# Ordering of the attention-value matmuls against the per-tile normalisation in a gated cross-attention and MoE kernel

A Trainium2 kernel in raw Bass, reviewed for correctness before it was run.

## The reference

~~~python
import numpy as np
import jax
import jax.numpy as jnp
def _softmax(x, axis=-1):
    return jax.nn.softmax(x, axis=axis)
def _gelu(x):
    return jax.nn.gelu(x, approximate=True)
def _silu(x):
    return jax.nn.silu(x)
def _sigmoid(x):
    return jax.nn.sigmoid(x)
def _layernorm(x, axis=-1, eps=1e-05):
    m = jnp.mean(x, axis=axis, keepdims=True)
    v = jnp.var(x, axis=axis, keepdims=True)
    return (x - m) / jnp.sqrt(v + eps)
def _scatter_add(tgt, idx, src, axis=0):
    return tgt.at[idx].add(src)
def _segment_sum(src, seg, n):
    return jax.ops.segment_sum(src, seg, n)
kernel_name = 'mk_flamingo_gated_d1_seqx_r8_662c69'
def setup_inputs(seed: int=0):
    np.random.seed(seed)
    _w = jnp.asarray
    def _rec_inputs():
        import jax
        import jax.numpy as jnp
        _rk = jax.random.key(seed)
        x = 7.22e-05 + 1 * jax.random.normal(jax.random.fold_in(_rk, 1), (16, 128, 256), jnp.float32)
        _lenS = 128 - jax.random.randint(jax.random.fold_in(_rk, 7), (16,), 0, max(1, 128 // 4) + 1, jnp.int32)
        _lenS2 = 128 - jax.random.randint(jax.random.fold_in(_rk, 8), (16,), 0, max(1, 128 // 4) + 1, jnp.int32)
        _ctx_2048P = jax.random.normal(jax.random.fold_in(_rk, 11), (16, 16, 256), jnp.float32)
        _ctx_2048c = jax.random.dirichlet(jax.random.fold_in(_rk, 511), 0.3 * jnp.ones((16,), jnp.float32), (16, 128))
        _ctx_2048t = jnp.einsum('bsk,bkd->bsd', _ctx_2048c, _ctx_2048P)
        _ctx_2048t = _ctx_2048t * jax.lax.rsqrt(jnp.mean(jnp.square(_ctx_2048t)) + 1e-12) * 0.953939
        ctx_2048 = -0.000514642 + 1.00011 * (_ctx_2048t + 0.3 * jax.random.normal(jax.random.fold_in(_rk, 611), (16, 128, 256), jnp.float32))
        _g = jax.random.normal(jax.random.fold_in(_rk, 9001), (2, 1), jnp.float32)
        _g = jnp.sign(_g) * jnp.maximum(jnp.abs(_g), 1.0) + (_g == 0) * 1.0
        g_xattn = _g[0]
        g_ffn = _g[1]
        return (x, ctx_2048, g_xattn, g_ffn)
    x, ctx_2048, g_xattn, g_ffn = _rec_inputs()
    def _L0_xattn_setup():
        import jax, jax.numpy as jnp
        import numpy as np
        D_MODEL = 256
        NUM_HEADS = 16
        HEAD_DIM = D_MODEL // NUM_HEADS
        def _fq_sym(x, axis):
            s = jnp.max(jnp.abs(x), axis=axis, keepdims=True) / 127.0
            s = jnp.maximum(s, 1e-08)
            q = jnp.clip(jnp.round(x / s), -127.0, 127.0) * s
            return x + jax.lax.stop_gradient(q - x)
        def _fq_unsigned(x, axis):
            s = jnp.max(x, axis=axis, keepdims=True) / 255.0
            s = jnp.maximum(s, 1e-08)
            q = jnp.clip(jnp.round(x / s), 0.0, 255.0) * s
            return x + jax.lax.stop_gradient(q - x)
        key = jax.random.key(seed)
        ks = jax.random.split(key, 8)
        B, N, M, C = (2, 256, 64, D_MODEL)
        return {'x': jax.random.normal(ks[0], (B, N, C), jnp.float32), 'cond': jax.random.normal(ks[1], (B, M, C), jnp.float32), 'Wq': jax.random.normal(ks[2], (C, C), jnp.float32) * 0.02, 'bq': jnp.zeros((C,), jnp.float32), 'Wkv': jax.random.normal(ks[3], (C, 2 * C), jnp.float32) * 0.02, 'bkv': jnp.zeros((2 * C,), jnp.float32), 'Wp': jax.random.normal(ks[4], (C, C), jnp.float32) * 0.02, 'bp': jnp.zeros((C,), jnp.float32)}
    _L0_xattn_all = _L0_xattn_setup()
    _L0_xattn_in = {k: v for k, v in _L0_xattn_all.items() if k in ('Wq', 'bq', 'Wkv', 'bkv', 'Wp', 'bp')}
    del _L0_xattn_all
    def _L0_ffn_setup():
        import jax, jax.numpy as jnp
        import numpy as np
        B, S, D = (2, 256, 256)
        I = 128
        E = 32
        K = 4
        NS = 1
        ALPHA = 7.0
        def _clamped_swiglu(x, wg, wu, wd):
            g = jnp.clip(x @ wg.T, -ALPHA, ALPHA)
            u = jnp.clip(x @ wu.T, -ALPHA, ALPHA)
            return jax.nn.silu(g) * u @ wd.T
        key = jax.random.key(seed)
        ks = jax.random.split(key, 9)
        s = 0.02
        return {'hidden': jax.random.normal(ks[0], (B, S, D), jnp.float32), 'router_w': jax.random.normal(ks[1], (E, D), jnp.float32) * s, 'expert_bias': jax.random.normal(ks[2], (E,), jnp.float32) * s, 'gate_w': jax.random.normal(ks[3], (E, I, D), jnp.float32) * s, 'up_w': jax.random.normal(ks[4], (E, I, D), jnp.float32) * s, 'down_w': jax.random.normal(ks[5], (E, D, I), jnp.float32) * s, 'shared_gate_w': jax.random.normal(ks[6], (NS * I, D), jnp.float32) * s, 'shared_up_w': jax.random.normal(ks[7], (NS * I, D), jnp.float32) * s, 'shared_down_w': jax.random.normal(ks[8], (D, NS * I), jnp.float32) * s}
    _L0_ffn_all = _L0_ffn_setup()
    _L0_ffn_in = {k: v for k, v in _L0_ffn_all.items() if k in ('router_w', 'expert_bias', 'gate_w', 'up_w', 'down_w', 'shared_gate_w', 'shared_up_w', 'shared_down_w')}
    del _L0_ffn_all
    return {'x': x, 'ctx_2048': ctx_2048, 'g_xattn': g_xattn, 'g_ffn': g_ffn, 'L0_xattn_Wq': _L0_xattn_in['Wq'], 'L0_xattn_bq': _L0_xattn_in['bq'], 'L0_xattn_Wkv': _L0_xattn_in['Wkv'], 'L0_xattn_bkv': _L0_xattn_in['bkv'], 'L0_xattn_Wp': _L0_xattn_in['Wp'], 'L0_xattn_bp': _L0_xattn_in['bp'], 'L0_ffn_router_w': _L0_ffn_in['router_w'], 'L0_ffn_expert_bias': _L0_ffn_in['expert_bias'], 'L0_ffn_gate_w': _L0_ffn_in['gate_w'], 'L0_ffn_up_w': _L0_ffn_in['up_w'], 'L0_ffn_down_w': _L0_ffn_in['down_w'], 'L0_ffn_shared_gate_w': _L0_ffn_in['shared_gate_w'], 'L0_ffn_shared_up_w': _L0_ffn_in['shared_up_w'], 'L0_ffn_shared_down_w': _L0_ffn_in['shared_down_w']}
def reference(x, ctx_2048, g_xattn, g_ffn, L0_xattn_Wq, L0_xattn_bq, L0_xattn_Wkv, L0_xattn_bkv, L0_xattn_Wp, L0_xattn_bp, L0_ffn_router_w, L0_ffn_expert_bias, L0_ffn_gate_w, L0_ffn_up_w, L0_ffn_down_w, L0_ffn_shared_gate_w, L0_ffn_shared_up_w, L0_ffn_shared_down_w):
    import jax
    import jax.numpy as jnp
    def _L0_xattn_ref(x, cond, Wq, bq, Wkv, bkv, Wp, bp):
        import jax, jax.numpy as jnp
        import numpy as np
        D_MODEL = 256
        NUM_HEADS = 16
        HEAD_DIM = D_MODEL // NUM_HEADS
        def _fq_sym(x, axis):
            s = jnp.max(jnp.abs(x), axis=axis, keepdims=True) / 127.0
            s = jnp.maximum(s, 1e-08)
            q = jnp.clip(jnp.round(x / s), -127.0, 127.0) * s
            return x + jax.lax.stop_gradient(q - x)
        def _fq_unsigned(x, axis):
            s = jnp.max(x, axis=axis, keepdims=True) / 255.0
            s = jnp.maximum(s, 1e-08)
            q = jnp.clip(jnp.round(x / s), 0.0, 255.0) * s
            return x + jax.lax.stop_gradient(q - x)
        B, N, C = x.shape
        H, hd = (NUM_HEADS, HEAD_DIM)
        q = (x @ Wq + bq).reshape(1, B * N, H, hd)
        kv = (cond @ Wkv + bkv).reshape(1, -1, 2, H, hd)
        k, v = (kv[:, :, 0], kv[:, :, 1])
        scale = 1.0 / np.sqrt(hd).astype(np.float32)
        q = jnp.transpose(q * scale, (0, 2, 1, 3))
        k = jnp.transpose(k, (0, 2, 1, 3))
        v = jnp.transpose(v, (0, 2, 1, 3))
        q = _fq_sym(q, axis=-1)
        k = _fq_sym(k, axis=-1)
        v = _fq_sym(v, axis=2)
        attn = jnp.einsum('bhqd,bhkd->bhqk', q, k)
        attn = jax.nn.softmax(attn.astype(jnp.float32), axis=-1)
        attn = _fq_unsigned(attn, axis=-1)
        out = jnp.einsum('bhqk,bhkd->bhqd', attn, v)
        out = jnp.transpose(out, (0, 2, 1, 3)).reshape(B, N, C)
        return out @ Wp + bp
    def _L0_ffn_ref(hidden, router_w, expert_bias, gate_w, up_w, down_w, shared_gate_w, shared_up_w, shared_down_w):
        import jax, jax.numpy as jnp
        import numpy as np
        B, S, D = (2, 256, 256)
        I = 128
        E = 32
        K = 4
        NS = 1
        ALPHA = 7.0
        def _clamped_swiglu(x, wg, wu, wd):
            g = jnp.clip(x @ wg.T, -ALPHA, ALPHA)
            u = jnp.clip(x @ wu.T, -ALPHA, ALPHA)
            return jax.nn.silu(g) * u @ wd.T
        Bb, Ss, Dd = hidden.shape
        flat = hidden.reshape(-1, Dd)
        T = flat.shape[0]
        logits = flat @ router_w.T
        scores = jnp.sqrt(jax.nn.softplus(logits))
        _, idx = jax.lax.top_k(scores + expert_bias, K)
        topv = jnp.take_along_axis(scores, idx, axis=1)
        topv = topv / (topv.sum(axis=-1, keepdims=True) + 1e-20)
        probs = jnp.zeros((T, E), flat.dtype).at[jnp.arange(T)[:, None], idx].set(topv)
        def body(acc, xs):
            wg, wu, wd, p = xs
            return (acc + p[:, None] * _clamped_swiglu(flat, wg, wu, wd), None)
        out, _ = jax.lax.scan(body, jnp.zeros_like(flat), (gate_w, up_w, down_w, probs.T))
        out = out + _clamped_swiglu(flat, shared_gate_w, shared_up_w, shared_down_w)
        return out.reshape(Bb, Ss, Dd)
    x = x + jnp.tanh(g_xattn[0]) * _L0_xattn_ref(_layernorm(x, axis=-1), ctx_2048, L0_xattn_Wq, L0_xattn_bq, L0_xattn_Wkv, L0_xattn_bkv, L0_xattn_Wp, L0_xattn_bp)
    x = x + jnp.tanh(g_ffn[0]) * _L0_ffn_ref(_layernorm(x, axis=-1), L0_ffn_router_w, L0_ffn_expert_bias, L0_ffn_gate_w, L0_ffn_up_w, L0_ffn_down_w, L0_ffn_shared_gate_w, L0_ffn_shared_up_w, L0_ffn_shared_down_w)
    return x
_drawn_inputs = setup_inputs
def setup_inputs(seed=0):
    import zlib
    import numpy as np
    out = dict(_drawn_inputs(seed))
    spreads = {'L0_xattn_bq': (0.0, 0.8), 'L0_xattn_bkv': (0.0, 0.316), 'L0_xattn_bp': (0.0, 0.1)}
    factors = {'ctx_2048': 5.375,
     'L0_xattn_Wq': 8.0,
     'L0_xattn_Wkv': 5.663,
     'L0_ffn_router_w': 8.0,
     'L0_ffn_expert_bias': 8.0,
     'L0_ffn_gate_w': 8.0,
     'L0_ffn_up_w': 8.0,
     'L0_ffn_down_w': 8.0,
     'L0_ffn_shared_gate_w': 5.138,
     'L0_ffn_shared_up_w': 5.13,
     'L0_ffn_shared_down_w': 5.112}
    for name, (base, spread) in spreads.items():
        noise = np.random.default_rng([zlib.crc32(name.encode()), seed]).standard_normal(out[name].shape)
        drawn = base * np.exp(spread * noise) if base else spread * noise
        out[name] = jnp.asarray(drawn.astype(out[name].dtype))
    for name, factor in factors.items():
        out[name] = (out[name] * factor).astype(out[name].dtype)
    return out
~~~

## The kernel before

This version failed with a data race:

~~~text
PsumBankConflict: PSUM bank conflict (core 0): DVE READ(O_ps) and the earlier PE WRITE(O_ps) both use PSUM bank 7, partitions 0-31, and nothing orders them: the earlier instruction is PE instruction #1042 and engine DVE is only synchronized with PE instructions through #1024. Two engines may not access one 2048-byte PSUM bank within the same 32-partition quadrant at the same time, reads included and whether or not their bytes overlap (here partitions 0-127 on PE and 0-127 on DVE): the bank is one single-ported RAM per partition and the hardware does not arbitrate. On trn2 the NEFF runs to completion and NRT reports TRAINIUM_NC_ERROR_TYPE_PSUM_COLLISION (NRT_EXEC_COMPLETED_WITH_ERR, code 1004), a colliding read can return corrupted data and a colliding Activation or DVE write is mostly dropped; measured for every pairing of a PE write, an Activation read or write and a DVE read or write in one block, clean across quadrants and across banks. Order the two with a semaphore wait, or put them on different banks. (neuron-cc's scheduler fences such pairs, in a pass concourse does not run; Tile serializes the accesses to each PSUM bank.)
Prior Instruction I-2118 :  PE Matmult out=[dt.float32@O_ps_set+256:[[512, 128], [1, 16]]] in=[dt.bfloat16@v_int_set+1792:[[4096, 128], [1, 16]], dt.bfloat16@pT_set+896:[[4096, 128], [1, 128]]] start_tensor_calc=False stop_tensor_calc=False tile_size=(128, 128) tile_position=(0, 0)  update:S[s_pv]++1
[cut]
~~~

~~~python
from contextlib import ExitStack
import numpy as np
import concourse.bass as bass
from concourse import mybir
ALU = mybir.AluOpType
ACT = mybir.ActivationFunctionType
AX = mybir.AxisListType
F32 = mybir.dt.float32
BF16 = mybir.dt.bfloat16
F16 = mybir.dt.float16
U8 = mybir.dt.uint8
U16 = mybir.dt.uint16
P = 128
ROUND = 1.5 * 2.0 ** 23
OFFSET = 1024.0
class Stage:
    def __init__(self, sem, step=1):
        self.sem, self.step, self.count = sem, step, 0
    def mark(self, instruction):
        instruction.then_inc(self.sem, self.step)
        self.count += self.step
        return self.sem, self.count
class Engine:
    def __init__(self, eng):
        self.eng, self.seen = eng, {}
    def need(self, *steps):
        for step in steps:
            if step is None:
                continue
            sem, value = step
            if self.seen.get(id(sem), 0) < value:
                self.seen[id(sem)] = value
                self.eng.wait_ge(sem, value)
        return self.eng
def build(nc, io):
    T, D = io["x"].shape
    H, HD = 16, D // 16
    E, S4 = io["router_wT"].shape[1], 4
    I = io["gateT"].shape[2]
    NT, C = T // P, D // P
    PAIRS = H // 2
    NE = E + 1
    LN255 = float(np.log(np.float64(255.0)))
    with ExitStack() as ctx:
        scopes = [ctx]
        def sb(name, shape, dt=F32):
            return scopes[-1].enter_context(nc.sbuf_tensor(name, shape, dt))
        def open_scope():
            scopes.append(ExitStack())
        def close_scope():
            scopes.pop().close()
        def stage(name, step=1):
            return Stage(ctx.enter_context(nc.semaphore(name)), step)
        pe, dve, act, pool, sp = (Engine(e) for e in (nc.tensor, nc.vector, nc.scalar, nc.gpsimd, nc.sync))
        x_sb = sb("x_sb", [P, NT, D])
        xn = sb("xn", [P, NT, D])
        xT = sb("xT", [P, C, T])
        cT = sb("cT", [P, C, T])
        wq = sb("wq", [P, C, D])
        wkv = sb("wkv", [P, C, 2 * D])
        wp = sb("wp", [P, C, D])
        rows = sb("rows", [1, 3 * D + 2])
        bv = sb("bv", [P, C])
        wr = sb("wr", [P, C, E])
        eb = sb("eb", [1, E])
        ones = sb("ones", [1, P])
        ident = sb("ident", [P, P])
        ident_b = sb("ident_b", [P, P], BF16)
        ident_h = sb("ident_h", [P, P], F16)
        gates = sb("gates", [P, 2])
        less_offset = sb("less_offset", [P, 1])
        S_ps = ctx.enter_context(nc.psum_tensor("S_ps", [P, 3, 2, 512], F32))
        T_ps = ctx.enter_context(nc.psum_tensor("T_ps", [P, 1, 512], F32))
        O_ps = ctx.enter_context(nc.psum_tensor("O_ps", [P, 2, D], F32))
        ld_x = stage("ld_x", 16)
        ld_w = stage("ld_w", 16)
        ld_c = stage("ld_c", 16)
        ld_l = stage("ld_l", 16)
        got_x = ld_x.mark(nc.sync.dma_start(x_sb[:], io["x"].rearrange("(n p) d -> p n d", p=P)))
        for src, dst in ((io["wq"], wq), (io["wkv"], wkv)):
            got_w = ld_w.mark(nc.sync.dma_start(dst[:], src.rearrange("(c p) d -> p c d", p=P)))
        got_w = ld_w.mark(nc.sync.dma_start(rows[:], io["rows"]))
        got_w = ld_w.mark(nc.sync.dma_start(bv[:], io["bv"]))
        got_c = ld_c.mark(nc.scalar.dma_start(cT[:], io["ctxT"].rearrange("(c p) t -> p c t", p=P)))
        got_l = ld_l.mark(nc.scalar.dma_start(wp[:], io["wp"].rearrange("(c p) d -> p c d", p=P)))
        got_l = ld_l.mark(nc.scalar.dma_start(wr[:], io["router_wT"].rearrange("(c p) e -> p c e", p=P)))
        got_l = ld_l.mark(nc.scalar.dma_start(eb[:], io["expert_bias"]))
        consts = stage("consts")
        made = consts.mark(nc.gpsimd.memset(ident[:], 0.0))
        pool.need(made)
        made = consts.mark(nc.gpsimd.affine_select(out=ident[:], in_=ident[:], compare_op=ALU.not_equal, fill=1.0,
                                                   base=0, pattern=[[-1, P]], channel_multiplier=1))
        pool.need(made)
        consts.mark(nc.gpsimd.tensor_copy(ident_b[:], ident[:]))
        consts.mark(nc.gpsimd.tensor_copy(ident_h[:], ident[:]))
        consts.mark(nc.gpsimd.memset(less_offset[:], -OFFSET))
        got_const = consts.mark(nc.gpsimd.memset(ones[:], 1.0))
        chain = stage("chain")
        def then(instruction):
            dve.need(chain.mark(instruction))
        root_s = stage("root_s")
        def inverse_root(out, var, tmp, y, n):
            then(nc.vector.tensor_scalar(tmp, var, 1e-5, None, ALU.add))
            act.need((chain.sem, chain.count))
            got = root_s.mark(nc.scalar.activation(y, tmp, ACT.Sqrt))
            dve.need(got)
            then(nc.vector.reciprocal(out, y))
            then(nc.vector.tensor_tensor(out, out, tmp, ALU.mult))
            then(nc.vector.tensor_tensor(out, out, y, ALU.add))
            then(nc.vector.tensor_scalar(out, out, 0.5, None, ALU.mult))
            then(nc.vector.reciprocal(out, out))
        stats = sb("stats", [P, NT, 6])
        mv = sb("mv", [P, NT, 2])
        rstd = sb("rstd", [P, NT])
        root_t = sb("root_t", [P, NT])
        root_y = sb("root_y", [P, NT])
        normed = stage("normed")
        def layer_norm():
            for n in range(NT):
                ins = nc.vector.bn_stats(stats[:, n, :], x_sb[:, n, :])
            then(ins)
            for n in range(NT):
                ins = nc.vector.bn_aggr(mv[:, n, :], stats[:, n, :])
            then(ins)
            inverse_root(rstd[:], mv[:, :, 1], root_t[:], root_y[:], NT)
            steps = []
            for n in range(NT):
                steps.append(normed.mark(nc.vector.tensor_scalar(xn[:, n, :], x_sb[:, n, :], mv[:, n, 0:1],
                                                                 rstd[:, n:n + 1], ALU.subtract, ALU.mult)))
            return steps
        turned = stage("turned")
        turned_out = stage("turned_out")
        free = {}
        def bank(k):
            return S_ps[:, k // 2, k % 2, :]
        def turn(src, dst, ready):
            out = []
            for g in range(NT // 2):
                k = g % 2
                pe.need(got_const, ready[2 * g], ready[2 * g + 1], free.get(k))
                for c in range(C):
                    for n in range(2):
                        ins = nc.tensor.transpose(bank(k)[:, (2 * c + n) * P:(2 * c + n + 1) * P],
                                                  src[:, 2 * g + n, c * P:(c + 1) * P], ident[:])
                got = turned.mark(ins)
                act.need(got)
                step = turned_out.mark(nc.scalar.copy(dst[:, :, 2 * g * P:(2 * g + 2) * P],
                                                      bank(k).rearrange("p (c t) -> p c t", c=C)))
                free[k] = step
                out.append(step)
            return out
        dve.need(got_x)
        steps = layer_norm()
        xT_steps = turn(xn, xT, steps)
        open_scope()
        qT = sb("qT", [P, PAIRS, T], BF16)
        kT = sb("kT", [P, PAIRS, T], BF16)
        v_int = sb("v_int", [P, NT, D], BF16)
        sq = sb("sq", [P, NT, H])
        neg_sq = sb("neg_sq", [P, NT, H])
        open_scope()
        vT = sb("vT", [P, C, T])
        proj = stage("proj")
        q4 = sb("q4", [P, 2, 2, H, 4, HD], BF16)
        quant = sb("quant", [P, 2, H, HD])
        kfull = sb("kfull", [P, 2, H, HD])
        rest1 = sb("rest1", [P, 2, H, HD])
        amax = sb("amax", [P, 2, H])
        rec = sb("rec", [P, 2, H])
        sk = sb("sk", [P, 2, H])
        then(nc.vector.memset(q4[:], 0.0))
        ready4 = stage("ready4")
        turn4 = stage("turn4")
        out4 = stage("out4")
        buf4_free = [None, None]
        def heads(row, w, w0, src, src_steps, scale, dst, keep_scale, split, count):
            for g in range(NT // 2):
                k = 2 + g % 2
                b = g % 2
                pe.need(src_steps[g], got_w, got_const, free.get(k))
                for n in range(2):
                    o = bank(k)[:, n * D:(n + 1) * D]
                    for c in range(C):
                        nc.tensor.matmul(o, src[:, c, (2 * g + n) * P:(2 * g + n + 1) * P], w[:, c, w0:w0 + D],
                                         start=(c == 0), stop=False)
                    ins = nc.tensor.matmul(o, ones[:], rows[:, row * D:(row + 1) * D], start=False, stop=True)
                dve.need(proj.mark(ins))
                ps = bank(k).rearrange("p (n h d) -> p n h d", n=2, h=H)
                then(nc.vector.tensor_reduce(amax[:], ps, AX.X, ALU.max, apply_absolute_value=True))
                s = keep_scale[:, 2 * g:2 * g + 2, :] if keep_scale is not None else sk[:]
                then(nc.vector.tensor_scalar(s, amax[:], scale / 127.0, 1e-8, ALU.mult, ALU.max))
                then(nc.vector.reciprocal(rec[:], s))
                if scale != 1.0:
                    then(nc.vector.tensor_scalar(rec[:], rec[:], scale, None, ALU.mult))
                rb = rec[:].unsqueeze(3).broadcast_to([P, 2, H, HD])
                ins = nc.vector.tensor_tensor(quant[:], ps, rb, ALU.mult)
                then(ins)
                free[k] = (chain.sem, chain.count)
                then(nc.vector.tensor_scalar(quant[:], quant[:], 127.0, -127.0, ALU.min, ALU.max))
                dve.need(buf4_free[b])
                if not split:
                    for n in range(2):
                        ins = nc.vector.tensor_scalar(q4[:, b, n, :, 0:3, :],
                                                      quant[:, n].unsqueeze(2).broadcast_to([P, H, 3, HD]),
                                                      ROUND, ROUND, ALU.add, ALU.subtract)
                else:
                    then(nc.vector.tensor_scalar(quant[:], quant[:], ROUND, ROUND, ALU.add, ALU.subtract))
                    sb_ = sk[:].unsqueeze(3).broadcast_to([P, 2, H, HD])
                    then(nc.vector.tensor_tensor(kfull[:], quant[:], sb_, ALU.mult))
                    hi, mid, lo = (q4[:, b, :, :, j, :] for j in range(3))
                    then(nc.vector.tensor_copy(hi, kfull[:]))
                    then(nc.vector.tensor_tensor(rest1[:], kfull[:], hi, ALU.subtract))
                    then(nc.vector.tensor_copy(mid, rest1[:]))
                    ins = nc.vector.tensor_tensor(lo, rest1[:], mid, ALU.subtract)
                step = ready4.mark(ins)
                for n in range(2):
                    k2 = 4 + n
                    pe.need(step, free.get(k2))
                    tb = bank(k2).bitcast(BF16)
                    for pair in range(PAIRS):
                        ins = nc.tensor.transpose(tb[:, pair * P:(pair + 1) * P],
                                                  q4[:, b, n, 2 * pair:2 * pair + 2, :, :].rearrange("p h s d -> p (h s d)"),
                                                  ident_b[:])
                    act.need(turn4.mark(ins))
                    t0 = (2 * g + n) * P
                    free[k2] = out4.mark(nc.scalar.copy(dst[:, :, t0:t0 + P],
                                                        tb.rearrange("p (c t) -> p c t", c=PAIRS)))
                buf4_free[b] = (turn4.sem, turn4.count)
            return (out4.sem, out4.count)
        k_ready = heads(1, wkv, 0, cT, [got_c] * 8, 1.0, kT, None, True, 0)
        q_ready = heads(0, wq, 0, xT, xT_steps, 0.25, qT, sq, False, 1)
        then(nc.vector.tensor_scalar(neg_sq[:], sq[:], -1.0, None, ALU.mult))
        vproj = stage("vproj")
        vout = stage("vout")
        for c in range(C):
            for t in range(T // 512):
                k = t % 2
                pe.need(free.get(k))
                for d in range(C):
                    ins = nc.tensor.matmul(bank(k), wkv[:, d, D + c * P:D + (c + 1) * P],
                                           cT[:, d, t * 512:(t + 1) * 512], start=(d == 0), stop=(d == C - 1))
                act.need(vproj.mark(ins))
                free[k] = vout.mark(nc.scalar.activation(vT[:, c, t * 512:(t + 1) * 512], bank(k), ACT.Identity,
                                                         bias=bv[:, c:c + 1]))
        dve.need((vout.sem, vout.count))
        vmax = sb("vmax", [P, C])
        sv = sb("sv", [P, C])
        rv = sb("rv", [P, C])
        vTi = sb("vTi", [P, C, T], BF16)
        then(nc.vector.tensor_reduce(vmax[:], vT[:], AX.X, ALU.max, apply_absolute_value=True))
        then(nc.vector.tensor_scalar(sv[:], vmax[:], 1.0 / 127.0, 1e-8, ALU.mult, ALU.max))
        then(nc.vector.reciprocal(rv[:], sv[:]))
        for c in range(C):
            ins = nc.vector.tensor_scalar(vT[:, c, :], vT[:, c, :], rv[:, c:c + 1], 127.0, ALU.mult, ALU.min)
        then(ins)
        then(nc.vector.tensor_scalar(vT[:], vT[:], -127.0, ROUND, ALU.max, ALU.add))
        ins = nc.vector.tensor_scalar(vTi[:], vT[:], ROUND, None, ALU.subtract)
        v_round = ready4.mark(ins)
        dve.need(got_l)
        for c in range(C):
            ins = nc.vector.tensor_scalar(wp[:, c, :], wp[:, c, :], sv[:, c:c + 1], None, ALU.mult)
        then(ins)
        wp_scaled = (chain.sem, chain.count)
        for g in range(NT // 4):
            k = 2 + g % 2
            pe.need(v_round, free.get(k))
            tb = bank(k).bitcast(BF16)
            for n in range(4):
                for c in range(C):
                    ins = nc.tensor.transpose(tb[:, (2 * n + c) * P:(2 * n + c + 1) * P],
                                              vTi[:, c, (4 * g + n) * P:(4 * g + n + 1) * P], ident_b[:])
            act.need(turn4.mark(ins))
            free[k] = out4.mark(nc.scalar.copy(v_int[:, 4 * g:4 * g + 4, :], tb.rearrange("p (n d) -> p n d", n=4)))
        v_ready = (out4.sem, out4.count)
        close_scope()
        NB_E = 2
        words = sb("words", [P, NB_E, T], U16)
        pT = sb("pT", [P, 2, 2, T // 2], BF16)
        hmax = sb("hmax", [P, 4, 2])
        nbias = sb("nbias", [P, 4, 1])
        nb_t = sb("nb_t", [P, 4, 1])
        psums = sb("psums", [P, NT, H, 2])
        norm = sb("norm", [P, NT, H])
        pool.need(q_ready, k_ready, v_ready, wp_scaled)
        filled = consts.mark(nc.gpsimd.memset(words[:], 0x6400))
        heads_out = xn
        s_mm, s_max, s_bias, s_exp = stage("s_mm"), stage("s_max"), stage("s_bias"), stage("s_exp")
        s_turn, s_evac, s_pv, s_norm = stage("s_turn"), stage("s_evac"), stage("s_pv"), stage("s_norm")
        U = NT * H
        score, expd, turnd, evac, pvd, biasd = {}, {}, {}, {}, {}, {}
        normd = {}
        bytes_of = words[:].bitcast(U8).rearrange("p b (t two) -> p b t two", two=2)
        word_f16 = words[:].bitcast(F16)
        t_bank = T_ps[:, 0, :].bitcast(F16)
        def do_scores(u, half):
            t, h = divmod(u, H)
            j = 2 * u + half
            pe.need(k_ready, q_ready, expd.get(j - 3), free.get(2 * (j % 3)), free.get(2 * (j % 3) + 1))
            r = 64 * (h % 2)
            for m in range(2):
                k0 = (2 * half + m) * 512
                ins = nc.tensor.matmul(S_ps[:, j % 3, m, :], qT[r:r + 64, h // 2, t * P:(t + 1) * P],
                                       kT[r:r + 64, h // 2, k0:k0 + 512], start=True, stop=True)
            score[j] = s_mm.mark(ins)
        def do_max(u, half):
            j = 2 * u + half
            dve.need(score[j], biasd.get(u - 4))
            s_max.mark(nc.vector.tensor_reduce(hmax[:, u % 4, half:half + 1], S_ps[:, j % 3, :, :], AX.XY, ALU.max))
        def do_bias(u):
            t, h = divmod(u, H)
            dve.need((s_max.sem, s_max.count), expd.get(2 * (u - 4) + 1))
            then(nc.vector.scalar_tensor_tensor(out=nb_t[:, u % 4, :], in0=hmax[:, u % 4, 0:1],
                                                scalar=hmax[:, u % 4, 1:2], in1=neg_sq[:, t, h:h + 1],
                                                op0=ALU.max, op1=ALU.mult))
            biasd[u] = s_bias.mark(nc.vector.tensor_scalar(nbias[:, u % 4, :], nb_t[:, u % 4, :], LN255, None, ALU.add))
        def do_exp(u, half):
            t, h = divmod(u, H)
            j = 2 * u + half
            act.need(biasd[u], filled, turnd.get((u - NB_E, half)))
            expd[j] = s_exp.mark(nc.scalar.activation(
                bytes_of[:, u % NB_E, half * (T // 2):(half + 1) * (T // 2), 0:1],
                S_ps[:, j % 3, :, :].rearrange("p m (n o) -> p (m n) o", o=1), ACT.Exp,
                bias=nbias[:, u % 4, :], scale=sq[:, t, h:h + 1], accum_out=psums[:, t, h, half:half + 1]))
        def do_turn(u, half):
            pe.need(expd[2 * u + half], evac.get((u, 0)) if half else evac.get((u - 1, 1)))
            for m in range(NT // 2):
                k0 = (half * (NT // 2) + m) * P
                ins = nc.tensor.transpose(t_bank[:, m * P:(m + 1) * P], word_f16[:, u % NB_E, k0:k0 + P], ident_h[:])
            turnd[u, half] = s_turn.mark(ins)
        def do_evac(u, half):
            e = act if half == 0 else dve
            e.need(turnd[u, half], pvd.get((u - 2, half)))
            o = pT[:, u % 2, half, :]
            if half == 0:
                ins = nc.scalar.activation(o, t_bank, ACT.Identity, bias=less_offset[:])
            else:
                ins = nc.vector.tensor_scalar(o, t_bank, OFFSET, None, ALU.subtract)
            evac[u, half] = (s_evac if half else s_evac0).mark(ins)
        s_evac0 = stage("s_evac0")
        def do_pv(u, half):
            t, h = divmod(u, H)
            pe.need(evac[u, half], v_ready, normd.get(t - 2))
            for m in range(NT // 2):
                kt = half * (NT // 2) + m
                ins = nc.tensor.matmul(O_ps[:, t % 2, h * HD:(h + 1) * HD], pT[:, u % 2, half, m * P:(m + 1) * P],
                                       v_int[:, kt, h * HD:(h + 1) * HD], start=(kt == 0), stop=(kt == NT - 1))
            pvd[u, half] = s_pv.mark(ins)
        def do_norm(t):
            dve.need(pvd[t * H + H - 1, 1], expd[2 * (t * H + H - 1) + 1])
            n = norm[:, t, :]
            then(nc.vector.tensor_tensor(n, psums[:, t, :, 0], psums[:, t, :, 1], ALU.add))
            then(nc.vector.reciprocal(n, n))
            then(nc.vector.tensor_scalar(n, n, 1e-8, None, ALU.max))
            normd[t] = s_norm.mark(nc.vector.tensor_tensor(
                heads_out[:, t, :].rearrange("p (h d) -> p h d", h=H), O_ps[:, t % 2, :].rearrange("p (h d) -> p h d", h=H),
                n.unsqueeze(2).broadcast_to([P, H, HD]), ALU.mult))
        for i in range(U + 2):
            a, b = i - 1, i - 2
            if i < U:
                do_scores(i, 0)
            if 0 <= a < U:
                do_exp(a, 0)
            if i < U:
                do_max(i, 0)
            if b >= 0:
                do_turn(b, 1)
                do_evac(b, 1)
                do_pv(b, 0)
            if i < U:
                do_scores(i, 1)
                do_max(i, 1)
                do_bias(i)
            if 0 <= a < U:
                do_turn(a, 0)
                do_exp(a, 1)
                do_evac(a, 0)
            if b >= 0:
                do_pv(b, 1)
                if b % H == H - 1:
                    do_norm(b // H)
        close_scope()
        open_scope()
        for k in range(6):
            free[k] = expd[2 * U - 1]
        hT = cT
        hT_steps = turn(heads_out, hT, [normd[t] for t in range(NT)])
        s_gate = stage("s_gate")
        pe.need(expd[2 * U - 1], evac[U - 1, 1])
        ins = nc.tensor.matmul(T_ps[:, 0, 0:2], ones[:], rows[:, 3 * D:3 * D + 2], start=True, stop=True)
        act.need(s_gate.mark(ins))
        gate_step = s_gate.mark(nc.scalar.activation(gates[:], T_ps[:, 0, 0:2], ACT.Tanh))
        dve.need(gate_step)
        pe.need(wp_scaled)
        s_res = stage("s_res")
        for g in range(NT // 2):
            k = 2 + g % 2
            pe.need(hT_steps[g], free.get(k))
            for n in range(2):
                o = bank(k)[:, n * D:(n + 1) * D]
                for c in range(C):
                    nc.tensor.matmul(o, hT[:, c, (2 * g + n) * P:(2 * g + n + 1) * P], wp[:, c, :],
                                     start=(c == 0), stop=False)
                ins = nc.tensor.matmul(o, ones[:], rows[:, 2 * D:3 * D], start=False, stop=True)
            dve.need(proj.mark(ins))
            xo = x_sb[:, 2 * g:2 * g + 2, :].rearrange("p n d -> p (n d)")
            free[k] = s_res.mark(nc.vector.scalar_tensor_tensor(out=xo, in0=bank(k), scalar=gates[:, 0:1], in1=xo,
                                                                op0=ALU.mult, op1=ALU.add))
        dve.need((s_res.sem, s_res.count), (turned.sem, turned.count))
        steps = layer_norm()
        x2_steps = turn(xn, xT, steps)
        lg = sb("lg", [P, NT, E])
        sc = sb("sc", [P, NT, E])
        t1 = sb("t1", [P, NT, E])
        t2 = sb("t2", [P, NT, E])
        SENT = -3.0e38
        choose = sb("choose", [P, NT, E + 8])
        chosen = sb("chosen", [P, NT, E + 8])
        top = sb("top", [P, NT, 8])
        prob = sb("prob", [P, NT, NE])
        psum1 = sb("psum1", [P, NT])
        bank_lg = bank(4)
        s_lg = stage("s_lg")
        pe.need(got_l, free.get(4))
        for n in range(NT):
            pe.need(x2_steps[n // 2])
            for c in range(C):
                ins = nc.tensor.matmul(bank_lg[:, n * E:(n + 1) * E], xT[:, c, n * P:(n + 1) * P], wr[:, c, :],
                                       start=(c == 0), stop=(c == C - 1))
        lg_done = s_lg.mark(ins)
        pe.need(free.get(5))
        ins = nc.tensor.matmul(bank(5)[:, 0:E], ones[:], eb[:], start=True, stop=True)
        eb_done = s_lg.mark(ins)
        dve.need(eb_done)
        ps_lg = bank_lg.rearrange("p (n e) -> p n e", n=NT)
        then(nc.vector.tensor_copy(lg[:], ps_lg))
        then(nc.vector.tensor_scalar(t1[:], lg[:], -1.0, None, ALU.mult))
        then(nc.vector.tensor_tensor(t1[:], lg[:], t1[:], ALU.min))
        act.need((chain.sem, chain.count))
        s_rt = stage("s_rt")
        act.need(s_rt.mark(nc.scalar.activation(t2[:], t1[:], ACT.Exp)))
        got = s_rt.mark(nc.scalar.activation(t1[:], t2[:], ACT.Ln, bias=1.0))
        dve.need(got)
        then(nc.vector.scalar_tensor_tensor(out=t1[:], in0=lg[:], scalar=0.0, in1=t1[:], op0=ALU.max, op1=ALU.add))
        act.need((chain.sem, chain.count))
        got = s_rt.mark(nc.scalar.activation(t2[:], t1[:], ACT.Sqrt))
        dve.need(got)
        then(nc.vector.tensor_scalar(t2[:], t2[:], 1e-18, None, ALU.max))
        then(nc.vector.reciprocal(sc[:], t2[:]))
        then(nc.vector.tensor_tensor(sc[:], sc[:], t1[:], ALU.mult))
        then(nc.vector.tensor_tensor(sc[:], sc[:], t2[:], ALU.add))
        then(nc.vector.tensor_scalar(sc[:], sc[:], 0.5, None, ALU.mult))
        then(nc.vector.memset(choose[:], SENT))
        then(nc.vector.tensor_tensor(choose[:, :, 0:E], sc[:], bank(5)[:, 0:E].unsqueeze(1).broadcast_to([P, NT, E]),
                                     ALU.add))
        for n in range(NT):
            ins = nc.vector.max(top[:, n, :], choose[:, n, :])
        then(ins)
        then(nc.vector.memset(top[:, :, S4:8], SENT))
        for n in range(NT):
            ins = nc.vector.match_replace(chosen[:, n, :], top[:, n, :], choose[:, n, :], 2.0 * -1.5e38)
        then(ins)
        then(nc.vector.tensor_tensor(prob[:, :, 0:E], chosen[:, :, 0:E], choose[:, :, 0:E], ALU.not_equal))
        then(nc.vector.tensor_tensor(prob[:, :, 0:E], prob[:, :, 0:E], sc[:], ALU.mult))
        then(nc.vector.tensor_reduce(psum1[:], prob[:, :, 0:E], AX.X, ALU.add))
        then(nc.vector.tensor_scalar(psum1[:], psum1[:], 1e-20, None, ALU.add))
        then(nc.vector.reciprocal(psum1[:], psum1[:]))
        then(nc.vector.tensor_scalar(psum1[:], psum1[:], 0.5, None, ALU.mult))
        then(nc.vector.tensor_tensor(prob[:, :, 0:E], prob[:, :, 0:E],
                                     psum1[:].unsqueeze(2).broadcast_to([P, NT, E]), ALU.mult))
        then(nc.vector.memset(prob[:, :, E:NE], 0.5))
        probs_step = (chain.sem, chain.count)
        probT = sb("probT", [NE, T])
        s_pt = stage("s_pt")
        for g in range(4):
            k = g % 2
            pe.need(probs_step, free.get(k))
            for n in range(4):
                ins = nc.tensor.transpose(bank(k)[0:NE, n * P:(n + 1) * P], prob[:, 4 * g + n, :], ident[:])
            act.need(turned.mark(ins))
            free[k] = s_pt.mark(nc.scalar.copy(probT[:, 512 * g:512 * (g + 1)], bank(k)[0:NE, :]))
        sp.need((s_pt.sem, s_pt.count))
        st_p = stage("st_p", 16)
        probs_stored = st_p.mark(nc.sync.dma_start(io["prob_scratch"], probT[:]))
        TB = 1024
        NSUB = TB // 512
        NTB = TB // P
        WB = 3
        HB = 2
        wg_sb = sb("wg_sb", [P, WB, C, I])
        wu_sb = sb("wu_sb", [P, WB, C, I])
        wd_sb = sb("wd_sb", [P, WB, D])
        pb_sb = sb("pb_sb", [P, WB, TB])
        gc = sb("gc", [P, 2, 512])
        uc = sb("uc", [P, 2, 512])
        th = sb("th", [P, 2, 512])
        gp = sb("gp", [P, 2, 512])
        hid = sb("hid", [P, HB, TB])
        ld_e = [stage(f"ld_e{n}", 16) for n in range(WB)]
        s_gu, s_gc, s_uc, s_th, s_gp, s_st, s_hid, s_dn = (
            stage(n) for n in ("s_gu", "s_gc", "s_uc", "s_th", "s_gp", "s_st", "s_hid", "s_dn"))
        def out_tile(n):
            if n < 4:
                return bank(4 + n // 2)[:, (n % 2) * D:(n % 2 + 1) * D]
            if n < 6:
                return T_ps[:, 0, (n % 2) * D:(n % 2 + 1) * D]
            return O_ps[:, n % 2, :]
        result = [sb(f"result{n}", [P, D]) for n in range(2)]
        st_o = stage("st_o", 16)
        s_fin = stage("s_fin")
        sp.need(probs_stored)
        act.need(probs_stored)
        gu_ready, gc_d, uc_d, gp_d, hid_d, dn_d, th_d, st_d = {}, {}, {}, {}, {}, {}, {}, {}
        fin = []
        items = [(b, e) for b in range(T // TB) for e in range(NE)]
        def load(i):
            b, e = items[i]
            w = i % WB
            sp.need(dn_d.get(i - WB), gp_d.get((i - WB, NSUB - 1)))
            ld_e[w].mark(nc.sync.dma_start(wg_sb[:, w], io["gateT"][e].rearrange("(c p) i -> p c i", p=P)))
            ld_e[w].mark(nc.sync.dma_start(wu_sb[:, w], io["upT"][e].rearrange("(c p) i -> p c i", p=P)))
            ld_e[w].mark(nc.sync.dma_start(wd_sb[:, w], io["downT"][e]))
            return ld_e[w].mark(nc.sync.dma_start(pb_sb[:, w], io["prob_scratch"][e:e + 1, b * TB:(b + 1) * TB]
                                                  .broadcast_to([P, TB])))
        loaded = {i: load(i) for i in range(WB)}
        def gate_up(i, s):
            b, e = items[i]
            j = NSUB * i + s
            t0 = b * TB + s * 512
            pe.need(loaded[i], gc_d.get(j - 2), uc_d.get(j - 2), free.get(j % 2), free.get(2 + j % 2))
            for w, o in ((wg_sb, bank(j % 2)), (wu_sb, bank(2 + j % 2))):
                for c in range(C):
                    ins = nc.tensor.matmul(o, w[:, i % WB, c, :], xT[:, c, t0:t0 + 512], start=(c == 0), stop=(c == C - 1))
            gu_ready[j] = s_gu.mark(ins)
        def hidden(i, s):
            j = NSUB * i + s
            q = j % 2
            dve.need(gu_ready[j], gp_d.get((i - 1, s)) if NSUB == 2 else None, th_d.get(j - 2))
            gc_d[j] = s_gc.mark(nc.vector.tensor_scalar(gc[:, q, :], bank(q), 7.0, -7.0, ALU.min, ALU.max))
            uc_d[j] = s_uc.mark(nc.vector.tensor_scalar(uc[:, q, :], bank(2 + q), 7.0, -7.0, ALU.min, ALU.max))
            act.need(gc_d[j], st_d.get(j - 2))
            th_d[j] = s_th.mark(nc.scalar.activation(th[:, q, :], gc[:, q, :], ACT.Tanh, scale=0.5))
            pool.need(loaded[i], gc_d[j], st_d.get(j - 2))
            gp_d[i, s] = s_gp.mark(nc.gpsimd.tensor_tensor(gp[:, q, :], gc[:, q, :], pb_sb[:, i % WB, s * 512:(s + 1) * 512],
                                                           ALU.mult))
            dve.need(th_d[j], gp_d[i, s])
            st_d[j] = s_st.mark(nc.vector.scalar_tensor_tensor(out=gp[:, q, :], in0=th[:, q, :], scalar=1.0,
                                                               in1=gp[:, q, :], op0=ALU.add, op1=ALU.mult))
            dve.need(st_d[j], uc_d[j], dn_d.get(i - HB))
            hid_d[i, s] = s_hid.mark(nc.vector.tensor_tensor(hid[:, i % HB, s * 512:(s + 1) * 512], gp[:, q, :],
                                                             uc[:, q, :], ALU.mult))
        def down(i):
            b, e = items[i]
            if e == 0 and b > 0:
                pe.need(fin[-1])
            if i == 0:
                pe.need(*(free.get(k) for k in (4, 5)), gate_step, eb_done, probs_step, lg_done)
            for n in range(NTB):
                pe.need(hid_d[i, n * P // 512])
                ins = nc.tensor.matmul(out_tile(n), hid[:, i % HB, n * P:(n + 1) * P], wd_sb[:, i % WB, :],
                                       start=(e == 0 and n % 2 == 0), stop=(e == NE - 1), skip_group_check=True)
            dn_d[i] = s_dn.mark(ins)
        def finish(b):
            for n in range(NTB):
                r = result[n % 2]
                t = b * NTB + n
                dve.need(dn_d[b * NE + NE - 1], (st_o.sem, 16 * (t - 1)) if t >= 2 else None)
                fin.append(s_fin.mark(nc.vector.scalar_tensor_tensor(out=r[:], in0=out_tile(n), scalar=gates[:, 1:2],
                                                                     in1=x_sb[:, t, :], op0=ALU.mult, op1=ALU.add)))
                act.need(fin[-1])
                st_o.mark(nc.scalar.dma_start(io["out"].rearrange("(n p) d -> n p d", p=P)[t], r[:]))
        for i in range(len(items) + 1):
            if i < len(items):
                for s in range(NSUB):
                    gate_up(i, s)
            if i > 0:
                down(i - 1)
                if i - 1 + WB < len(items):
                    loaded[i - 1 + WB] = load(i - 1 + WB)
            if i > 0 and items[i - 1][1] == NE - 1:
                finish(items[i - 1][0])
            if i < len(items):
                for s in range(NSUB):
                    hidden(i, s)
        sp.need((st_o.sem, st_o.count), probs_stored)
        act.need((st_o.sem, st_o.count))
        close_scope()
def kernel(x, ctx_2048, g_xattn, g_ffn, L0_xattn_Wq, L0_xattn_bq, L0_xattn_Wkv, L0_xattn_bkv, L0_xattn_Wp,
           L0_xattn_bp, L0_ffn_router_w, L0_ffn_expert_bias, L0_ffn_gate_w, L0_ffn_up_w, L0_ffn_down_w,
           L0_ffn_shared_gate_w, L0_ffn_shared_up_w, L0_ffn_shared_down_w):
    import concourse.bacc as bacc
    from concourse.bass_utils import run_bass_kernel_spmd as run
    n = np.asarray
    D = x.shape[-1]
    bkv = n(L0_xattn_bkv)
    arrays = {
        "x": n(x).reshape(-1, D),
        "ctxT": n(ctx_2048).reshape(-1, D).T,
        "wq": n(L0_xattn_Wq), "wkv": n(L0_xattn_Wkv), "wp": n(L0_xattn_Wp),
        "rows": np.concatenate([n(L0_xattn_bq), bkv[:D], n(L0_xattn_bp), n(g_xattn).reshape(1),
                                n(g_ffn).reshape(1)])[None, :],
        "bv": bkv[D:].reshape(-1, 128).T,
        "router_wT": n(L0_ffn_router_w).T,
        "expert_bias": n(L0_ffn_expert_bias)[None, :],
        "gateT": np.concatenate([n(L0_ffn_gate_w), n(L0_ffn_shared_gate_w)[None]]).transpose(0, 2, 1),
        "upT": np.concatenate([n(L0_ffn_up_w), n(L0_ffn_shared_up_w)[None]]).transpose(0, 2, 1),
        "downT": np.concatenate([n(L0_ffn_down_w), n(L0_ffn_shared_down_w)[None]]).transpose(0, 2, 1),
    }
    arrays = {k: np.ascontiguousarray(a) for k, a in arrays.items()}
    nc = bacc.Bacc("TRN2", target_bir_lowering=False, num_devices=1)
    io = {k: nc.dram_tensor(f"in_{k}", a.shape, mybir.dt.from_np(a.dtype), kind="ExternalInput").ap()
          for k, a in arrays.items()}
    T = arrays["x"].shape[0]
    io["out"] = nc.dram_tensor("out_y", (T, D), F32, kind="ExternalOutput").ap()
    io["prob_scratch"] = nc.dram_tensor("prob_scratch", (arrays["gateT"].shape[0], T), F32, kind="Internal").ap()
    build(nc, io)
    r = run(nc, [{f"in_{k}": a for k, a in arrays.items()}], core_ids=[0])
    return r.results[0]["out_y"].reshape(x.shape)
~~~

## The change

The attention loop accumulates probability-times-value products for sixteen heads into one half of `O_ps`, and VectorE then normalises that token tile into `heads_out`. Both halves of `O_ps` lie in one PSUM bank, so the first value matmul of a token tile now waits for the normalisation of the tile just before it. The rest of the three-deep score pipeline stays as it was, with scores, exponentials and transposes of later heads still running ahead.

~~~diff
--- before.py
+++ after.py
@@ -338,9 +338,9 @@
             evac[u, half] = (s_evac if half else s_evac0).mark(ins)
         s_evac0 = stage("s_evac0")
         def do_pv(u, half):
             t, h = divmod(u, H)
-            pe.need(evac[u, half], v_ready, normd.get(t - 2))
+            pe.need(evac[u, half], v_ready, normd.get(t - 1))
             for m in range(NT // 2):
                 kt = half * (NT // 2) + m
                 ins = nc.tensor.matmul(O_ps[:, t % 2, h * HD:(h + 1) * HD], pT[:, u % 2, half, m * P:(m + 1) * P],
                                        v_int[:, kt, h * HD:(h + 1) * HD], start=(kt == 0), stop=(kt == NT - 1))
~~~

## The check

The check is the build for the chip, then a run in the instruction-level simulator with its race detector on. The run must end, and the outputs must be finite and agree with the reference within bounds. The ways it can end:

A. it passes
B. a data race: two accesses to the same memory (SBUF, PSUM or DRAM) that nothing orders, a PSUM bank conflict among them
C. a semaphore race: a wait that different increments can meet, or an increment or clear that is not ordered with a wait and can change what the wait sees
D. deadlock or hang: instructions wait on each other for ever, whether the build finds the cycle, the simulator stops, or the run times out
E. NaN or inf turns up in an output or on the way
F. wrong values: finite, but they differ from the reference by more than the check allows
G. a read of memory that was never written or still holds another tile's data, or an access out of bounds
H. the build refuses the kernel: no space, an operand or instruction that the hardware rules do not allow, or a check of the builder such as low-precision accumulation
I. the chip stops the program with an error

## The review, before the run

**The changed wait.** `O_ps` is `[P, 2, D]` in fp32, 2 × 256 × 4 = 2048 bytes, so both halves are bank 7. `do_norm(t)` reads it on VectorE after `pvd[t * H + H - 1, 1]`. The next PE write to that bank is `do_pv((t+1)*H, 0)`, which now needs `normd.get(t - 1)` in its own numbering, i.e. the norm of the tile just finished.

The entry exists by then. `do_norm(b // H)` is emitted at the end of the trip with `b % H == H - 1`, and the next tile's first `do_pv` comes one trip later. So `.get` returns None only for tile 0. Older norms are implied, since `s_norm` is incremented by VectorE alone. In between PE issues only scores (banks 0–5) and turns (bank 6).

**Deadlock.** Every wait names a count already emitted, so emission order is a valid execution order. The norm waits for `pvd` and `expd` emitted before it, and PE waits for the norm after both. No cycle.

**Written bits in bank 7.** `start=(kt == 0)` clears the whole bank's bits. `do_pv(b,0)` and `do_pv(b,1)` belong to one head with no other PV matmul between them, so no open group is cut. Finished heads keep their data, as the Trainium skill's PSUM page states.

**Rest of the attention loop.**
- Scores: `expd.get(j - 3)` is always emitted first, and exp follows max through `biasd`.
- `T_ps`: each turn waits for the other half's evacuation.
- `words` and `pT`: guarded by `turnd` and `pvd` two units back.
- `s_evac0` and `s_evac` each have one incrementing engine.

**After attention, which the earlier run never reached.**
- `turn(heads_out, hT, …)`: banks 0 and 1 wait for `expd[2U-1]`; rewriting `cT` follows `turned`, hence all projection reads.
- Gate matmul in `T_ps`: waits for `evac[U-1, 1]`; `evac[U-1, 0]` is implied by the last turn.
- Second layer norm: `dve.need(…, (turned.sem, turned.count))` protects `xn`.
- Router banks 4 and 5: PE does not rewrite them until `down(0)`, which needs `probs_step`.
- `gate_up`: banks 0–3 are guarded by `gc_d`/`uc_d` of `j-2`.
- `gp`: Pool names only `st_d[j-2]`, but `gc_d[j]` also lies after the `hid` read of `j-2` on VectorE.
- Weight slots: four DMAs give 64 per load on a per-slot semaphore, and each wait takes the full total.
- `down`: even `n` clears the bank, odd `n` overwrites, later experts add to both; block 1 waits for `fin[-1]`.
- Reused SBUF scopes: first writers have synchronised through PE and ACT marks.

**Least trusted place.** `finish` uses one semaphore for two output buffers: `(st_o.sem, 16 * (t - 1)) if t >= 2`. At t = 2 VectorE waits for 16 while stores 0 and 1 may both be in flight, 32 increments in all. The skill's DMA page says completions of one issuing engine are not FIFO, and that a shared semaphore can reach a count by mixing two DMAs. On silicon `result[0]` could then be overwritten early. Both stores have the same shape and go through the ACT queue, so a detector that orders one queue's completions accepts this; a stricter one reports a semaphore race. No line of the code closes this.

**Numerics and initialisation.** `0x6400` is 1024 in fp16, so byte and offset are exact. `norm` carries 1/(255·sum), and the 0.5 in `prob` matches the tanh form of silu. The 1e-8 floors and the `wp` scaling by `sv` match the reference. `q4`'s fourth slot, `choose`, `top` and `prob` are fully written. Rare rounding flips in quantisation or top-k remain a small risk. Shapes are unchanged from a version that built.

Chances: A 0.60, B 0.09, C 0.17, D 0.02, E 0.01, F 0.07, G 0.02, H 0.01, I 0.01.

Forecast: A

## The result

The version failed with a semaphore race.

~~~text
SemaphoreRace: DVE (I-18760) waits for semaphore $142 st_o >= 16, which can be met by Activation (I-18755) (incremented it to 16) and also by Activation (I-18758) (incremented it to 32): on hardware the wait may pass after either.
~~~

## The repair

A later version passed the same check. Against the failing version:

~~~diff
--- before.py
+++ after.py
@@ -504,7 +504,7 @@
             if n < 6:
                 return T_ps[:, 0, (n % 2) * D:(n % 2 + 1) * D]
             return O_ps[:, n % 2, :]
-        result = [sb(f"result{n}", [P, D]) for n in range(2)]
+        result = [sb(f"result{n}", [P, D]) for n in range(NTB)]
         st_o = stage("st_o", 16)
         s_fin = stage("s_fin")
         sp.need(probs_stored)
@@ -561,9 +561,9 @@
             dn_d[i] = s_dn.mark(ins)
         def finish(b):
             for n in range(NTB):
-                r = result[n % 2]
+                r = result[n]
                 t = b * NTB + n
-                dve.need(dn_d[b * NE + NE - 1], (st_o.sem, 16 * (t - 1)) if t >= 2 else None)
+                dve.need(dn_d[b * NE + NE - 1], (st_o.sem, 16 * NTB * b) if b else None)
                 fin.append(s_fin.mark(nc.vector.scalar_tensor_tensor(out=r[:], in0=out_tile(n), scalar=gates[:, 1:2],
                                                                      in1=x_sb[:, t, :], op0=ALU.mult, op1=ALU.add)))
                 act.need(fin[-1])
~~~

## Which parts matter

Each of these was run through the same check:

- only the part of the repair at lines 507 to 507 (from `result = [sb(f"result{n}", [P, D]) for n in range(2)]`) of the failing version: failed with a semaphore race, as before
- only the part of the repair at lines 564 to 566 (from `r = result[n % 2]`) of the failing version: was refused by the build ("IndexError: list index out of range /   line 615, in kernel: build(nc, io) /   line 580, in build: finish(items[i - 1][0])")

## Why

The fault is in `finish`, in a line that the change does not touch:

`dve.need(dn_d[b * NE + NE - 1], (st_o.sem, 16 * (t - 1)) if t >= 2 else None)`

`result` has two buffers and `st_o` counts the stores from both of them. Each store is issued on the ACT queue and adds 16. Before VectorE overwrites `result[n % 2]` for tile t, it waits for 16·(t − 1). That count is meant to say that the store of tile t − 2 is done.

Take block 0.
- Tile 0 is written and ACT issues its store, which brings `st_o` to 16.
- Tile 1 goes to the other buffer with no wait on `st_o`, and its store brings `st_o` to 32.
- At t = 2 VectorE waits for `st_o` >= 16 before it rewrites `result[0]`.

The store of tile 1 waits only for `fin[-1]` of tile 1, which precedes that wait on VectorE. Nothing holds the store back until the wait has passed, so both stores can be in flight. A count of 16 can then be made up of increments from both.

The message says this. The wait is for 16, a value that only t = 2 gives. One Activation increment brings the semaphore to 16 (tile 0) and another to 32 (tile 1). Every later t has the same shape: at t = 3 the wait is for 32 while the store of tile 2 may already be adding towards 48.

The edit under review, `normd.get(t - 1)`, has no part in this race. The bank 7 conflict of the earlier version is not reported here, and the repair leaves that line alone and passes. The `st_o` line was already in the earlier version, which reported the bank conflict instead.

The repair has three lines that work together.
- `range(NTB)` makes eight buffers, one for each tile of a block (NTB = 1024 / 128 = 8). No buffer is reused inside a block, so block 0 needs no wait on `st_o`.
- `r = result[n]` uses them.
- `(st_o.sem, 16 * NTB * b) if b else None` makes block 1 wait for 128. That is the total of all eight stores of block 0. The first store of block 1 needs `fin[-1]` of tile 8, which VectorE writes after this wait. No other increment can be in flight, so only full completion of block 0 meets the wait.

This cures the race, since it removes the ambiguous count and the early overwrite together.

The part runs agree. The allocation alone leaves `result[n % 2]` and the old wait in place and fails with a semaphore race as before. The lines at 564 to 566 alone index past a list of two, and the build stops with an IndexError. So the larger list by itself does not remove the race. By the code it is the new wait that does, though no run tried that wait apart from `result[n]`; the larger list is what lets that version build and, with `result[n]`, lets block 0 drop its waits.

Three variants were not run. Eight buffers with `r = result[n]` but the old wait should still race, because the count would still be partial. Two buffers with one semaphore each should also be sound. So should two buffers and a wait for 16·t, at the price of a stall for each store.

## On a chip

It can do harm on a chip. The Trainium skill's page on DMA says that a store's 16 engines finish independently, and that two DMAs in flight on one semaphore can meet a count before the earlier one is done. VectorE could then write tile 2 into `result[0]` while a slow engine is still reading tile 0 from it, putting wrong rows in the output; no chip run is shown, so how often is not known.

## The review in hindsight

The review found the cause and chose another letter. It named `finish` as the place of least trust, quoted `(st_o.sem, 16 * (t - 1)) if t >= 2`, counted 16 against 32 at t = 2, and wrote "No line of the code closes this". It then gave C 0.17 and forecast A.

The step that went wrong is "Both stores have the same shape and go through the ACT queue, so a detector that orders one queue's completions accepts this". The sentence goes on to allow for a stricter detector, so as a condition it is not false; the forecast leaned on the lenient one, and nothing supported that. The review had just cited the opposite rule, that completions of one issuing engine are not FIFO. The same shape and the same queue do not help, because each store is spread over engines that finish independently.

The kernel's own habits were a further sign. Its other DMA semaphores are waited on only at the full total issued so far, as in `got_w`, `got_l` and `probs_stored`, and the weight slots have one semaphore each in `ld_e`. `st_o` inside `finish` is the only one waited on at a partial count with a later DMA free to run. An open suspicion with the numbers worked out should have carried the forecast.

The checks on the changed line itself, the written bits of bank 7 and deadlock are consistent with the run and with the later version passing.

## What to carry to other kernels

For each wait on a DMA semaphore, list every DMA that may have been issued on it before the wait passes. If the wait is for less than their full total, and nothing holds the uncounted ones back until the counted ones are complete, it is ambiguous, even when all of them go through one queue. Two ways to remove the ambiguity are a semaphore for each in-flight buffer, and a wait for a total beyond which nothing can yet be in flight; make the same list again for whichever is used. When a change removes the first failure, review the code that the earlier run may never have reached, because an old fault there can be the next one reported.
